# A change to a kernel

A Trainium2 kernel in raw Bass. Each change is traced through the code before it is run; then its result is given, and at the end why.

## The inputs

From the reference program:

~~~python
kernel_name = 'mk_perceiver_d2_seqx_r4_8350c2'
~~~

The reference program's inputs, by name, type and shape:

~~~text
x: float32 [32, 32, 256]
ctx_1024: float32 [32, 257, 256]
itok_BxS_8_8191: int32 [32, 32]
itok_BxS2_1_8191: int32 [32, 257]
mask_BxSxS2_if1: int32 [32, 32, 257]
L0_xattn_W_q: float32 [256, 256]
L0_xattn_W_k: float32 [256, 256]
L0_xattn_W_v: float32 [256, 256]
L0_xattn_W_o: float32 [256, 256]
L0_attn_w_qkv: float32 [256, 768]
L0_attn_b_qkv: float32 [768]
L0_attn_w_out: float32 [256, 256]
L0_attn_b_out: float32 [256]
L0_ffn_w_gate: float32 [768, 256]
L0_ffn_w_up: float32 [768, 256]
L0_ffn_w_down: float32 [256, 768]
L1_xattn_edge_index: int32 [2, 16]
L1_xattn_Wq: float32 [256, 256]
L1_xattn_bq: float32 [256]
L1_xattn_Wk: float32 [256, 256]
L1_xattn_bk: float32 [256]
L1_xattn_Wv: float32 [256, 256]
L1_xattn_bv: float32 [256]
L1_attn_lt_w_in: float32 [768, 256]
L1_attn_lt_b_in: float32 [768]
L1_attn_lt_w_out: float32 [256, 256]
L1_attn_lt_b_out: float32 [256]
L1_attn_st_w_in: float32 [768, 256]
L1_attn_st_b_in: float32 [768]
L1_attn_st_w_out: float32 [256, 256]
L1_attn_st_b_out: float32 [256]
L1_attn_protos: float32 [8, 256]
L1_attn_fus_w: float32 [256, 512]
L1_attn_fus_b: float32 [256]
L1_ffn_router_weight: float32 [256, 8]
L1_ffn_w1: float32 [8, 256, 704]
L1_ffn_w2: float32 [8, 352, 256]
~~~

## The kernel

This version passes the check below. Parts that the changes do not touch are left out, as marked.

~~~python
from contextlib import ExitStack
import numpy as np
import concourse.bass as bass
from concourse import mybir
F32 = mybir.dt.float32
I32 = mybir.dt.int32
BF16 = mybir.dt.bfloat16
ALU = mybir.AluOpType
ACT = mybir.ActivationFunctionType
AX = mybir.AxisListType
RMAX = bass.bass_isa.ReduceOp.max
NB, SQ, D, SK = 32, 32, 256, 257
NH, DH = 16, 16
P = 128
NT = NB * SQ // P
BT = P // SQ
KT = D // P
NG = NH // 4
# ... lines 19 to 21 left out
NE, FE = 8, 352
FCH = [(0, 128), (128, 128), (256, 96)]
T_ALL = NT * P
MB = (2 * T_ALL - NE) // P + NE
# ... lines 26 to 28 left out
LN_EPS = 1e-5
# ... lines 30 to 35 left out
NBLK = 3 * KT * FF // QB
def at_least(eng, sem, value):
    if isinstance(value, int) and value <= 0:
        return
    eng.wait_ge(sem, value)
def alone(eng, sem):
    eng.sem_inc(sem, 1)
class Steps:
    def __init__(self, sem):
        self.sem, self.base, self.n = sem, 0, 0
    def enter(self, i, first, per):
        self.start, self.per, self.first = self.base + self.n, per, first
        self.base, self.n = self.start + (i - first) * per, 0
    def leave(self, count):
        assert self.n == self.per, (self.n, self.per)
        self.base, self.n = self.start + count * self.per, 0
    def done(self, ins):
        ins.then_inc(self.sem, 1)
        self.n += 1
        return self.base + self.n
    def now(self):
        return self.base + self.n
    def link(self, eng, ins):
        eng.wait_ge(self.sem, self.done(ins))
# ... lines 60 to 68 left out
def build(nc, a, out):
    with ExitStack() as ctx:
        def sb(name, shape, dt=F32, where=ctx):
            return where.enter_context(nc.sbuf_tensor(name, shape, dt))
        def sem(name):
            return ctx.enter_context(nc.semaphore(name))
        psum = ctx.enter_context(nc.psum_tensor("psum", [P, 8, 512], F32))
        bank = [psum[:, i, :] for i in range(8)]
# ... lines 77 to 85 left out
        loaded = {name: sem("loaded_" + name) for name in GROUPS}
        x_loaded, stored = sem("x_loaded"), sem("stored")
        def run(phase):
            own = []
            def phase_sem(name):
                own.append(nc.alloc_semaphore(name=name))
# ... lines 92 to 106 left out
        self.headq = cst[:, C_HEADQ:C_HEADQ + P]
        self.head = cst[:, C_HEAD:C_HEAD + 4]
        self.row = cst[:, C_ROW:C_ROW + 4]
        self.eq = cst[:, C_EQ:C_EQ + SQ]
        self.causal = cst[:, C_CAUSAL:C_CAUSAL + SQ]
# ... lines 112 to 114 left out
        self.half = cst[:, C_HALF:C_HALF + 16]
        self.head8 = cst[:, C_HEAD8:C_HEAD8 + 8]
        self.quarter = cst[:, C_QUARTER:C_QUARTER + 4]
        self.ones = cst[:, C_ONES:C_ONES + SQ]
# ... lines 119 to 127 left out
        self.ones = cst[:, E_ONES:E_ONES + P]
# ... lines 129 to 136 left out
GROUPS = {
    "xattn": ("xa_q", "xa_k", "xa_v", "xa_o"),
    "ratio": ("ra_qkv", "ra_o", "ra_bqk", "ra_bv", "ra_bo"),
    "cross": ("cx_q", "cx_k", "cx_v", "cx_bq", "cx_bk", "cx_bv"),
    "segs": ("lt_qkv", "lt_o", "lt_bqk", "lt_bv", "lt_bo", "st_qkv", "st_o", "st_bqk", "st_bv", "st_bo",
             "protos", "fus", "fus_b"),
# ... lines 143 to 145 left out
def distance_attention(nc, a, sb_, sem, bank, c, cst, x, w, loaded, x_loaded, wn):
    with ExitStack() as own:
        def sb(name, shape, dt=F32):
            return sb_(name, shape, dt, own)
        PER = NBLK // (BT * (NT - 2))
# ... lines 151 to 161 left out
        bias = [sb(f"bias{i}", [P, NG, SK]) for i in range(2)]
        kT = [sb(f"kT{i}", [P, KT, SK]) for i in range(2)]
        v = [sb(f"v{b}", [P, 2, D]) for b in range(BT)]
        s_sb = [sb(f"s_sb{i}", [P, NG, SK]) for i in range(2)]
        prob = [sb(f"prob{i}", [P, NG, SK]) for i in range(2)]
        mx, negm = sb("mx", [P, BT, NG]), sb("negm", [P, BT, NG])
        esum, rden = [sb(f"esum{i}", [P, BT, NG]) for i in range(2)], sb("rden", [P, BT, NG])
        pT = [sb(f"pT{i}", [P, NG, 2, P]) for i in range(2)]
# ... lines 170 to 173 left out
        oT, xn, xT = sb("oT", [P, KT, P]), sb("xn", [P, D]), sb("xT", [P, KT, P])
        stat, mv, rstd = sb("stat", [P, 6]), sb("mv", [P, 2]), sb("rstd", [P, 1])
        veps = sb("veps", [P, 1])
# ... lines 177 to 180 left out
        st = Steps(sem("xa_dve_steps"))
        scales_ready, pool_steps = sem("scales_ready"), Steps(sem("xa_pool_steps"))
        pos_ready, round_set = sem("pos_ready"), sem("round_set")
        k_full, k_done = [sem("k0_full"), sem("k1_full")], [sem("k0_done"), sem("k1_done")]
        v_full, v_done = sem("v_full"), sem("v_done")
        misc_full, misc_done = sem("misc_full"), sem("misc_done")
        s_full, s_done, qbd_ready = sem("s_full"), sem("s_done"), sem("qbd_ready")
        negm_ready, p_ready = sem("negm_ready"), sem("p_ready")
        pt_full, pt_done = sem("pt_full"), [sem("pt0_done"), sem("pt1_done")]
        pv_done, keys_read = sem("pv_done"), sem("keys_read")
        var_ready, rstd_ready, xn_ready = sem("var_ready"), sem("rstd_ready"), sem("xn_ready")
        dist_ready, bias_ready = sem("dist_ready"), sem("bias_ready")
        last_ready, rden_ready, oT_ready = sem("last_ready"), sem("rden_ready"), sem("oT_ready")
# ... lines 194 to 203 left out
        with nc.Block() as block:
# ... lines 205 to 239 left out
                def root(t):
                    pool.wait_ge(var_ready, t + 1)
                    nc.gpsimd.tensor_tensor(rstd[:], veps[:], c.half[:, 0:1], ALU.pow).then_inc(rstd_ready, 1)
# ... lines 243 to 432 left out
            def _(dve):
                def norm_stats(t):
                    st.link(dve, nc.vector.bn_stats(stat[:], x[:, t, :]))
                    st.link(dve, nc.vector.bn_aggr(mv[:], stat[:]))
                    nc.vector.tensor_scalar(veps[:], mv[:, 1:2], LN_EPS, None, ALU.add).then_inc(var_ready, 1)
# ... lines 438 to 472 left out
                def copy_turned(n):
# ... lines 474 to 481 left out
                    nc.vector.tensor_tensor(
                        last_own[t % 2][:, :, b, :], prob[n % 2][:, :, SK - 1:SK].broadcast_to([P, NG, SQ]),
                        c.eq.unsqueeze(1).broadcast_to([P, NG, SQ]), ALU.mult).then_inc(last_ready, 1)
                def denominators(t):
                    dve.wait_ge(p_ready, 4 * BT * (t + 1))
# ... lines 487 to 489 left out
                    nc.vector.tensor_tensor(
                        rden_own[:], rden[:].rearrange("p b g -> p g b").unsqueeze(3).broadcast_to([P, NG, BT, SQ]),
                        c.eq.unsqueeze(1).unsqueeze(1).broadcast_to([P, NG, BT, SQ]), ALU.mult).then_inc(rden_ready, 1)
                def own_heads_of(i):
# ... lines 494 to 496 left out
                    mine = o_keys[:, b:b + 2, :, :].rearrange("p b j q -> p (b j) q")
# ... lines 498 to 507 left out
                def combine(t):
# ... lines 509 to 521 left out
                    dve.sem_inc(oT_ready, 1)
# ... lines 523 to 525 left out
                def scales(i):
                    at = slice(i * NBLK // 3, (i + 1) * NBLK // 3)
# ... lines 528 to 532 left out
                    nc.vector.reciprocal(wrecip[:, at], wscale[:, at]).then_inc(scales_ready, 1)
# ... lines 534 to 564 left out
def turn_tokens(nc, dst, src, c):
    for k in range(KT):
        ins = nc.tensor.transpose(dst[:, P * k:P * k + P], src[:, P * k:P * k + P], c.ident)
    return ins
def project_qk(nc, dst, weight, xT):
    for m in range(2 * KT):
        for k in range(KT):
            ins = nc.tensor.matmul(dst[:, P * m:P * m + P], weight[:, k, P * m:P * m + P], xT[:, k, :],
                                   start=(m == 0 and k == 0), stop=True, skip_group_check=True)
    return ins
def project_tokens(nc, dst, lhs_T, weight):
    n = weight.shape[1]
    for k in range(n):
        ins = nc.tensor.matmul(dst[:, 0:D], lhs_T[:, k, :], weight[:, k, :], start=(k == 0), stop=(k == n - 1))
    return ins
def spread_heads(eng, kbd, kT, head):
    src = kT[:].rearrange("p (b k) -> p b k", b=BT)
    return eng.tensor_tensor(kbd, src.unsqueeze(2).broadcast_to([P, BT, 4, SQ]),
                             head.unsqueeze(1).unsqueeze(3).broadcast_to([P, BT, 4, SQ]), ALU.mult)
def spread_batches(eng, vbd, v, c):
    each = [P, 2 * NG, 2, 32]
    return eng.tensor_tensor(vbd[:, :, :, 0:32], v[:].rearrange("p (n d) -> p n d", d=32).unsqueeze(2).broadcast_to(each),
                             c.pair.unsqueeze(1).unsqueeze(3).broadcast_to(each), ALU.mult)
def mark_batches(eng, vbd, c):
    return eng.tensor_copy(vbd[:, :, :, 32], c.pair.unsqueeze(1).broadcast_to([P, 2 * NG, 2]))
def per_batch(nc, dst, left, right, col, first):
    for m in range(KT):
        for b in range(BT):
            for f in range(2):
                lo, at = 64 * f, col + P * m
                ins = nc.tensor.matmul(dst[SQ * b:SQ * b + SQ, f, at:at + P], left(lo, m, b), right(lo, m, b),
                                       start=first and m == 0, stop=True, skip_group_check=True)
    return ins
def tokens(xT):
    return lambda lo, m, b: xT[lo:lo + 64, m, SQ * b:SQ * b + SQ]
def heads_apart(bd):
    return lambda lo, m, b: bd[lo:lo + 64, m, b, :, :].rearrange("p h k -> p (h k)")
def in_banks(scores):
    return scores[:].rearrange("p (f n) k -> p f (n k)", f=2)
def weigh_values(nc, dst, pT, vbd, c):
    for i in range(NG):
        for pair in range(2):
            for two in range(2):
                rows, n = slice(64 * pair, 64 * pair + 64), 4 * i + 2 * two
                ins = nc.tensor.matmul(
                    dst[64 * two:64 * two + 64, pair, :].rearrange("p (b n) -> p b n", b=2)[:, :, 33 * i:33 * i + 33],
                    pT[rows, n:n + 2, :].rearrange("p h q -> p (h q)"),
                    vbd[rows, 2 * (2 * (i % 2) + i // 2) + two, :, :], start=(i == 0), stop=True,
                    skip_group_check=True)
    return ins
def turn_blocks(nc, pT, prob):
    return nc.vector.transpose(pT[:].rearrange("p n q -> p (n q)"), prob[:].rearrange("p n k -> p (n k)"))
def shares(src):
    return src[:].rearrange("p j (b n) -> p (j b) n", b=2)[:, :, 0:33 * NG].rearrange("p b (i n) -> p i b n", i=NG)
def own_heads(nc, o, src, rden):
    for h in range(4):
        own, at = slice(SQ * h, SQ * h + SQ), DH * (h % 2)
        ins = nc.vector.tensor_tensor(
            o[own, :].rearrange("p (b i d) -> p i b d", b=BT, i=NG),
            shares(src)[own, :, :, at:at + DH],
            rden[own, :].rearrange("p (i b) -> p i b", b=BT).unsqueeze(3).broadcast_to([SQ, NG, BT, DH]), ALU.mult)
    return ins
def to_features(nc, oT, o):
    return nc.vector.transpose(oT[:].rearrange("p j (b q) -> p b j q", b=BT),
                               o[:].rearrange("p (b j n) -> p b j n", b=BT, j=2))
def slots(eng, step, steps=None, per=None):
    for u in (-2, -1, 0):
        step(u)
    with eng.Fori(1, NT - 3) as u:
        if steps:
            steps.enter(u, 1, per)
        step(u)
        if steps:
            steps.leave(NT - 4)
    for u in range(NT - 3, NT + 1):
        step(u)
def there(u, count=NT):
    return not isinstance(u, int) or 0 <= u < count
def ratio_attention(nc, a, sb_, sem, psum, bank, c, x, w, loaded):
    with ExitStack() as own:
        def sb(name, shape, dt=F32):
# ... lines 646 to 865 stand in the diff
            return sb_("ff_" + name, shape, dt, own)
        def fsem(name):
            return sem("ff_" + name)
        T = NT * P
        stats, mv = sb("stats", [P, NT, 6]), sb("mv", [P, NT, 2])
        veps, rstd = sb("veps", [P, NT]), sb("rstd", [P, NT])
        xn, xT = sb("xn", [P, NT, D]), sb("xT", [P, KT, T])
        gate, up, sig = sb("gate", [P, FT, T]), sb("up", [P, FT, T]), sb("sig", [P, FT, T])
        X, G, U, H, O = range(5)
        peak, top = sb("peak", [P, 5, 2 * FT]), sb("top", [P, 5])
        topall, scale, inv = sb("topall", [P, 5]), sb("scale", [P, 5]), sb("inv", [P, 5])
        w_gate_T, w_up_T = sb("w_gate_T", [P, KT, FF]), sb("w_up_T", [P, KT, FF])
        w_down_T = sb("w_down_T", [P, FT, D])
        st = Steps(fsem("dve_steps"))
        wt_full, wt_done = fsem("wt_full"), fsem("wt_done")
        pool_steps = Steps(fsem("pool_steps"))
        veps_ready, rstd_ready = fsem("veps_ready"), fsem("rstd_ready")
        top_ready, topall_ready = [fsem(f"top_ready{i}") for i in range(5)], [fsem(f"topall_ready{i}") for i in range(5)]
        xn_ready, xT_full, xT_done = fsem("xn_ready"), fsem("xT_full"), fsem("xT_done")
# ... lines 885 to 887 left out
        h_1, h_ready, o_1, o_ready, y_full = fsem("h_1"), fsem("h_ready"), fsem("o_1"), fsem("o_ready"), fsem("y_full")
        act_steps, round_by = Steps(fsem("act_steps")), sb("round_by", [P, 1])
        round_set = fsem("round_set")
        def turned(copy, n):
# ... lines 892 to 897 left out
        with nc.Block() as block:
            @block.gpsimd
            def _(pool):
                pool.wait_ge(veps_ready, 1)
                nc.gpsimd.tensor_tensor(rstd[:], veps[:], c.half[:, 0:NT], ALU.pow).then_inc(rstd_ready, 1)
# ... lines 903 to 924 left out
            def _(act):
                for n in range(9):
                    act.wait_ge(wt_full, n + 1)
                    turned(nc.scalar.copy, n).then_inc(wt_done, 1)
                for i in range(NT // 2):
                    act.wait_ge(xT_full, i + 1)
                    src = bank[i % 2][:].rearrange("p (j k t) -> p j k t", j=2, k=KT)
                    for j in range(2):
                        at = P * (2 * i + j)
                        ins = nc.scalar.copy(xT[:, :, at:at + P], src[:, j, :, :])
                    ins.then_inc(xT_done, 1)
                act.wait_ge(round_set, 1)
                for n in range(4 * FT):
# ... lines 938 to 940 left out
                    nc.scalar.copy(dst[:, m, 512 * h:512 * h + 512], bank[2 + n % 6][:]).then_inc(gu_done, 1)
                    if n >= 2 * FT and h == 1:
                        act.wait_ge(gate_ready, m + 1)
                        act_steps.link(act, nc.scalar.activation(sig[:, m, :], gate[:, m, :], ACT.Sigmoid))
                        nc.scalar.activation(sig[:, m, :], sig[:, m, :], ACT.Identity, bias=round_by[:],
                                             scale=65536.0).then_inc(sig_ready, 1)
# ... lines 947 to 958 left out
            def _(pe):
# ... lines 960 to 971 left out
                for i in range(NT // 2):
                    pe.wait_ge(xn_ready, i + 1)
# ... lines 974 to 976 left out
                    ins.then_inc(xT_full, 1)
                pe.wait_ge(xT_done, NT // 2)
# ... lines 979 to 988 left out
                for t in range(NT):
                    if t % (NT // 4) == 0:
                        pe.wait_ge(o_ready, FT * (4 * t // NT + 1))
# ... lines 992 to 994 left out
                    ins.then_inc(y_full, 1)
            @block.vector
            def _(dve):
# ... lines 998 to 1004 left out
                nc.vector.tensor_scalar(veps[:], mv[:, :, 1], LN_EPS, None, ALU.add).then_inc(veps_ready, 1)
                dve.wait_ge(rstd_ready, 1)
# ... lines 1007 to 1010 left out
                def scales(i, n):
                    nc.vector.tensor_reduce(top[:, i:i + 1], peak[:, i, 0:n], AX.X, ALU.max).then_inc(top_ready[i], 1)
# ... lines 1013 to 1015 left out
                    nc.vector.reciprocal(inv[:, i:i + 1], scale[:, i:i + 1]).then_inc(scale_set[i], 1)
# ... lines 1017 to 1024 left out
                dve.wait_ge(scale_set[X], 1)
# ... lines 1026 to 1060 left out
def two_stage(eng, step, steps=None, per=None):
# ... lines 1062 to 1073 left out
        def sb(name, shape, dt=F32):
            return sb_("cx_" + name, shape, dt, own)
# ... lines 1076 to 1078 left out
        xn, xT = sb("xn", [P, D]), sb("xT", [P, KT, P])
        stat, mv, veps, rstd = sb("stat", [P, 6]), sb("mv", [P, 2]), sb("veps", [P, 1]), sb("rstd", [P, 1])
# ... lines 1081 to 1084 left out
        mx, nb = sb("mx", [P, 1]), sb("nb", [P, 1])
        raw, esum, rden = sb("raw", [P, SK]), sb("esum", [P, 1]), sb("rden", [P, 1])
        prob, plast = sb("prob", [P, SK]), sb("plast", [P, BT])
        pT, plT = sb("pT", [P, 2, P]), sb("plT", [BT, P])
        mix, mixT, y = sb("mix", [P, D]), sb("mixT", [P, KT, P]), sb("y", [P, D])
        x_bank, q_bank, k_bank, s_bank, p_bank, a_bank, y_bank, mixT_bank = bank[0:8]
        st = Steps(csem("dve_steps"))
        passed_dve, passed_sp = csem("passed_dve"), csem("passed_sp")
# ... lines 1093 to 1095 left out
        var_ready, rstd_ready, xn_ready = csem("var_ready"), csem("rstd_ready"), csem("xn_ready")
        xT_full, xT_done, q_full, q_done = csem("xT_full"), csem("xT_done"), csem("q_full"), csem("q_done")
        k_full, k_done, qb_ready = csem("k_full"), csem("k_done"), csem("qb_ready")
        s_full, nb_ready, e_ready = csem("s_full"), csem("nb_ready"), csem("e_ready")
        p_ready, p_full, p_done = csem("p_ready"), csem("p_full"), csem("p_done")
        a_full, a_done, y_full, y_done = csem("a_full"), csem("a_done"), csem("y_full"), csem("y_done")
# ... lines 1102 to 1124 left out
                def step(u):
                    if there(u + 2):
                        pool.wait_ge(var_ready, u + 3)
                        nc.gpsimd.tensor_tensor(rstd[:], veps[:], c.half[:, 0:1], ALU.pow).then_inc(rstd_ready, 1)
# ... lines 1129 to 1271 left out
def segment_attention(nc, a, sb_, sem, psum, bank, c, x, w, loaded, ex):
    with ExitStack() as own:
        def sb(name, shape, dt=F32):
            return sb_("sg_" + name, shape, dt, own)
        def gsem(name):
            return sem("sg_" + name)
        U = 2 * NT
        kinds = ("lt", "st")
        xn, xT = [sb(f"xn{i}", [P, D]) for i in range(2)], sb("xT", [P, NT, KT, P])
        stat, mv = sb("stat", [P, 6]), [sb(f"mv{i}", [P, 2]) for i in range(2)]
        veps, rstd = [sb(f"veps{i}", [P, 1]) for i in range(2)], [sb(f"rstd{i}", [P, 1]) for i in range(2)]
        qT, kT = [sb(f"qT{i}", [P, KT, P]) for i in range(2)], sb("kT", [P, KT, P])
        kbd = [sb(f"kbd{i}", [P, KT, BT, 4, SQ]) for i in range(2)]
        v, vbd = sb("v", [P, D]), [sb(f"vbd{i}", [P, 2 * NG, 2, 33]) for i in range(2)]
        score, prob = [sb(f"score{i}", [P, NH, SQ]) for i in range(2)], [sb(f"prob{i}", [P, NH, SQ]) for i in range(2)]
        pT, mx = [sb(f"pT{i}", [P, NH, SQ]) for i in range(2)], sb("mx", [P, NH])
        o_own, sums, rden = sb("o_own", [P, D]), sb("sums", [P, NG * BT]), sb("rden", [P, NG * BT])
        o, oT = sb("o", [P, D]), [[sb(f"oT{s}{i}", [P, KT, P]) for i in range(2)] for s in range(2)]
# ... lines 1290 to 1293 left out
        shut, ones = sb("shut", [P, SQ]), sb("ones", [P, P])
        wide, fold = sb("wide", [P, 2 * KT, P]), sb("fold", [P, KT, D])
        row, column = sb("row", [P, D]), sb("column", [P, KT])
        s_banks, qk_bank, o_banks = psum[:, 0:2, :], bank[3], psum[:, 5:7, :]
        f_bank, v_bank, y_bank = bank[2], bank[4], bank[7]
# ... lines 1299 to 1302 left out
        st = Steps(gsem("dve_steps"))
        var_ready, rstd_ready, xn_ready = gsem("var_ready"), gsem("rstd_ready"), gsem("xn_ready")
        consts_set, marked = gsem("consts_set"), gsem("marked")
# ... lines 1306 to 1336 left out
                def root(t):
                    pool.wait_ge(var_ready, t + 1)
                    nc.gpsimd.tensor_tensor(rstd[t % 2][:], veps[t % 2][:], c.half[:, 0:1], ALU.pow) \
                        .then_inc(rstd_ready, 1)
# ... lines 1341 to 1504 left out
                def norm_stats(t):
                    i = t % 2
                    st.link(dve, nc.vector.bn_stats(stat[:], x[:, t, :]))
                    at_least(dve, xn_ready, t - 1)
                    st.link(dve, nc.vector.bn_aggr(mv[i][:], stat[:]))
                    nc.vector.tensor_scalar(veps[i][:], mv[i][:, 1:2], LN_EPS, None, ALU.add).then_inc(var_ready, 1)
                def norm_apply(t):
                    i = t % 2
                    dve.wait_ge(rstd_ready, t + 1)
                    at_least(dve, f_full, f_use["xT", t - 2] if t > 1 else 0)
                    nc.vector.tensor_scalar(xn[i][:], x[:, t, :], mv[i][:, 0:1], rstd[i][:], ALU.subtract, ALU.mult) \
                        .then_inc(xn_ready, 1)
# ... lines 1517 to 1613 left out
def experts(nc, a, sb_, sem, bank, c, x, w, loaded, ex, stored, out):
    with ExitStack() as own:
        def sb(name, shape, dt=F32):
            return sb_("ex_" + name, shape, dt, own)
# ... lines 1618 to 1620 left out
        PAIRS = 2 * NT
        RING = 4
# ... lines 1623 to 1664 left out
        with nc.Block() as block:
# ... lines 1666 to 1817 left out
            def _(dve):
# ... lines 1819 to 1837 left out
                nc.vector.tensor_tensor(logit[:], logits3, over(most), ALU.subtract).then_inc(sub_ready, 1)
# ... lines 1839 to 1855 left out
                nc.vector.tensor_tensor(route[:], prob[:], both[:], ALU.mult).then_inc(route_ready, 1)
# ... lines 1857 to 1876 left out
                wide = [P, PAIRS, MB + 1]
# ... lines 1878 to 1935 left out
def _by_head(weight):
    wt = np.asarray(weight).reshape(KT, 2, 4, DH, -1)
    return np.ascontiguousarray(wt.transpose(2, 0, 3, 1, 4).reshape(P, 2, -1))
# ... lines 1939 to 1941 left out
def _column(vector):
    return np.ascontiguousarray(np.asarray(vector).reshape(-1, P).T)
def _constants():
# ... lines 1945 to 1954 left out
    ratio = 2.0 ** (-8.0 / NH)
# ... lines 1956 to 1982 left out
def kernel(**inputs):
# ... lines 1984 to 1987 left out
    host = {
        "cst": _constants(),
        "x": i["x"].reshape(NT, P, D).transpose(1, 0, 2),
        "ctx_T": ctx.transpose(0, 2, 1).reshape(NB, KT, P, SK).transpose(0, 2, 1, 3),
        "ctx": ctx,
        "ctx_rows": ctx[:, SK - 1, :].reshape(NT, BT, D),
        "ctx_last_T": ctx[:, SK - 1, :].T.reshape(KT, P, NB).transpose(1, 0, 2),
        "qpos_T": i["itok_BxS_8_8191"].T,
        "kpos": i["itok_BxS2_1_8191"],
        "mask": i["mask_BxSxS2_if1"],
# ... lines 1998 to 2004 stand in the diff
        "w_down": i["L0_ffn_w_down"].reshape(KT, P, FF).transpose(1, 0, 2).reshape(P, -1, QB),
        "cx_q": _blocks(i["L1_xattn_Wq"]), "cx_k": _plain(i["L1_xattn_Wk"]), "cx_v": _blocks(i["L1_xattn_Wv"]),
        "cx_bq": _column(i["L1_xattn_bq"]), "cx_bk": _column(i["L1_xattn_bk"]), "cx_bv": i["L1_xattn_bv"],
        "lt_qkv": _blocks(i["L1_attn_lt_w_in"]), "lt_o": _to_heads(i["L1_attn_lt_w_out"]),
        "lt_bqk": _column(i["L1_attn_lt_b_in"][:2 * D]), "lt_bv": _by_head(i["L1_attn_lt_b_in"][2 * D:]),
        "lt_bo": _column(i["L1_attn_lt_b_out"]),
        "st_qkv": _blocks(i["L1_attn_st_w_in"]), "st_o": _by_head(i["L1_attn_st_w_out"].T),
        "st_bqk": _column(i["L1_attn_st_b_in"][:2 * D]), "st_bv": _by_head(i["L1_attn_st_b_in"][2 * D:]),
        "st_bo": _column(i["L1_attn_st_b_out"]),
# ... lines 2014 to 2033 left out
~~~

## The check

Each version is built for the chip and then run in the instruction-level simulator with its race detector on. The run must end, and the outputs must be finite and agree with the reference within bounds. A version can fail by a data race, a semaphore race, a deadlock, NaN or inf, wrong values, a read of memory that it has not written, or a refusal by the build. The simulator fills memory that was never written with NaN and refuses most reads of bytes that still belong to an earlier tile. The race detector takes semaphore waits and drains, with what follows from them, as order. Queue order serves between TensorE's matmuls and transposes, except in the row-tile case below; on another engine it does not order a compute instruction's write after an earlier compute instruction's read, whatever the distance. It also counts as data races, when nothing orders them, two engines on one PSUM bank and 32-partition quadrant, reads included; two matmuls from different row tiles of one tiling mode into one bank and quadrant; and two Pool instructions in which different Q7 cores both read or both write the same 16 partitions, the cores being counted from each operand's start partition. A wait on an engine's compute instruction covers its earlier compute instructions. Most reads of SBUF or PSUM bytes last written under another tensor's name are refused, padding included.

## Change 1, to the kernel above

~~~diff
--- before.py
+++ after.py
@@ -646,220 +646,235 @@
             return sb_("ra_" + name, shape, dt, own)
         def rsem(name):
             return sem("ra_" + name)
-        xn, xT = sb("xn", [P, D]), sb("xT", [P, KT, P])
-        stat, mv, veps, rstd = sb("stat", [P, 6]), sb("mv", [P, 2]), sb("veps", [P, 1]), sb("rstd", [P, 1])
-        bq2, q_norm = sb("bq2", [P, KT]), sb("q_norm", [P, NH])
-        qm2T, q2T, kT = sb("qm2T", [P, KT, P]), sb("q2T", [P, KT, P]), sb("kT", [P, P])
-        kbd, k2bd = sb("kbd", [P, KT, BT, 4, SQ]), sb("k2bd", [P, KT, BT, 4, SQ])
-        v, vbd = sb("v", [P, D]), sb("vbd", [P, 2 * NG, 2, 33])
-        num, den, prob = (sb(name, [P, NH, SQ]) for name in ("num", "den", "prob"))
-        square, dot = sb("square", [P, NH, SQ]), sb("dot", [P, NH, SQ])
-        mx, rden = sb("mx", [P, NH]), sb("rden", [P, NG * BT])
-        pT, o, oT = sb("pT", [P, NH, SQ]), sb("o", [P, D]), sb("oT", [P, KT, P])
+        xn, xT = [sb(f"xn{i}", [P, D]) for i in range(2)], [sb(f"xT{i}", [P, KT, P]) for i in range(3)]
+        stat, mv = sb("stat", [P, 6]), [sb(f"mv{i}", [P, 2]) for i in range(2)]
+        veps, rstd = [sb(f"veps{i}", [P, 1]) for i in range(2)], [sb(f"rstd{i}", [P, 1]) for i in range(2)]
+        bq2, wide, row = sb("bq2", [P, KT]), sb("wide", [P, KT, P]), sb("row", [P, D])
+        qm2T, q2T = [sb(f"qm2T{i}", [P, KT, P]) for i in range(2)], [sb(f"q2T{i}", [P, KT, P]) for i in range(2)]
+        kT = sb("kT", [P, KT, P])
+        kbd, k2bd = ([sb(f"{name}{i}", [P, KT, BT, 4, SQ]) for i in range(2)] for name in ("kbd", "k2bd"))
+        v, vbd = sb("v", [P, D]), [sb(f"vbd{i}", [P, 2 * NG, 2, 33]) for i in range(2)]
+        square, inverse, num, prob, pT = ([sb(f"{name}{i}", [P, NH, SQ]) for i in range(2)]
+                                          for name in ("square", "inverse", "num", "prob", "pT"))
+        mx, sums, rden = sb("mx", [P, NH]), sb("sums", [P, NG * BT]), sb("rden", [P, NG * BT])
+        o_own, o, oT = sb("o_own", [P, D]), sb("o", [P, D]), [sb(f"oT{i}", [P, KT, P]) for i in range(2)]
         s_banks, x_bank, qk_bank, v_bank, o_banks, y_bank = psum[:, 0:2, :], *bank[2:5], psum[:, 5:7, :], bank[7]
-        q_sums = v_bank[:, D:D + NH]
-        st, pst = Steps(rsem("dve_steps")), Steps(rsem("pool_steps"))
-        passed_dve, passed_pool, passed_pe = rsem("passed_dve"), rsem("passed_pool"), rsem("passed_pe")
+        st = Steps(rsem("dve_steps"))
+        consts_set, marked, row_full, row_ready = rsem("consts_set"), rsem("marked"), rsem("row_full"), rsem("row_ready")
         var_ready, rstd_ready, xn_ready = rsem("var_ready"), rsem("rstd_ready"), rsem("xn_ready")
-        xT_full, xT_done, qk_full = rsem("xT_full"), rsem("xT_done"), rsem("qk_full")
-        k_ready, qk_done = rsem("k_ready"), rsem("qk_done")
-        kbd_ready, k2_ready = [rsem("kbd0_ready"), rsem("kbd1_ready")], rsem("k2_ready")
-        bias_of_head = sb("bias_of_head", [P, 4])
+        xT_full, xT_done, qk_full, qk_done = rsem("xT_full"), rsem("xT_done"), rsem("qk_full"), rsem("qk_done")
+        k_ready, q2_ready, kbd_ready, k2_ready = rsem("k_ready"), rsem("q2_ready"), rsem("kbd_ready"), rsem("k2_ready")
         v_full, v_done, vbd_ready = rsem("v_full"), rsem("v_done"), rsem("vbd_ready")
-        s_full, s_read, sub_ready, p_ready = rsem("s_full"), rsem("s_read"), rsem("sub_ready"), rsem("p_ready")
-        pT_ready, o_full, o_done = rsem("pT_ready"), rsem("o_full"), rsem("o_done")
-        oT_ready, y_full, y_done = rsem("oT_ready"), rsem("y_full"), rsem("y_done")
-        den_ready, inverse_ready = rsem("den_ready"), rsem("inverse_ready")
+        s_full, s_read, inverse_ready = rsem("s_full"), rsem("s_read"), rsem("inverse_ready")
         ratio_ready, masked_ready = rsem("ratio_ready"), rsem("masked_ready")
-        bias_added, consts_set = rsem("bias_added"), rsem("consts_set")
-        marked = rsem("marked")
+        sub_ready, p_ready, pT_ready = rsem("sub_ready"), rsem("p_ready"), rsem("pT_ready")
+        o_full, o_read, o_ready, oT_ready = rsem("o_full"), rsem("o_read"), rsem("o_ready"), rsem("oT_ready")
+        y_full, y_done, bias_added = rsem("y_full"), rsem("y_done"), rsem("bias_added")
+        FIRST = -4
         with nc.Block() as block:
             @block.gpsimd
             def _(pool):
-                def root(n):
-                    pool.wait_ge(var_ready, n + 1)
-                    nc.gpsimd.tensor_tensor(rstd[:], veps[:], c.half[:, 0:1], ALU.pow).then_inc(rstd_ready, 1)
-                def step(u):
-                    if there(u + 3):
-                        root(u + 3)
+                pool.wait_ge(loaded["ratio"], 16 * len(GROUPS["ratio"]))
+                for i in range(2):
+                    mark_batches(nc.gpsimd, vbd[i], c).then_inc(marked, 1)
+                pool.wait_ge(marked, 2)
+                for u in range(FIRST, NT + 1):
+                    if there(u + 4):
+                        pool.wait_ge(var_ready, u + 5)
+                        nc.gpsimd.tensor_tensor(rstd[u % 2][:], veps[u % 2][:], c.half[:, 0:1], ALU.pow) \
+                            .then_inc(rstd_ready, 1)
                     if there(u + 2):
-                        pool.wait_ge(k_ready, u + 3)
-                        at_least(pool, s_full, u + 2)
-                        alone(pool, passed_pool)
-                        spread_heads(nc.gpsimd, kbd[:, 0, :, :, :], kT, c.head).then_inc(kbd_ready[0], 1)
-                        pool.wait_ge(xn_ready, u + 3)
-                        alone(pool, passed_pool)
-                        nc.gpsimd.tensor_tensor(x[:, u + 2, :], x[:, u + 2, :], w["ra_bo"][:], ALU.add) \
-                            .then_inc(bias_added, 1)
+                        n = u + 2
+                        pool.wait_ge(k_ready, n + 1)
+                        at_least(pool, s_full, n - 1)
+                        for m in range(KT):
+                            ins = spread_heads(nc.gpsimd, kbd[n % 2][:, m, :, :, :], kT[:, m, :], c.head)
+                        ins.then_inc(kbd_ready, 1)
+                        pool.wait_ge(xn_ready, n + 1)
+                        pool.wait_ge(row_ready, 1)
+                        nc.gpsimd.tensor_tensor(x[:, n, :], x[:, n, :], row[:], ALU.add).then_inc(bias_added, 1)
                     if there(u + 1):
-                        pool.wait_ge(inverse_ready, u + 2)
-                        at_least(pool, p_ready, u + 1)
-                        nc.gpsimd.tensor_tensor(num[:], square[:], den[:], ALU.mult).then_inc(ratio_ready, 1)
-                        pool.wait_ge(ratio_ready, u + 2)
-                        nc.gpsimd.tensor_tensor(num[:], num[:], c.causal.unsqueeze(1).broadcast_to([P, NH, SQ]),
-                                                ALU.add).then_inc(masked_ready, 1)
-                        pool.wait_ge(v_done, u + 2)
-                        at_least(pool, o_full, u + 1)
-                        alone(pool, passed_pool)
-                        spread_batches(nc.gpsimd, vbd, v, c).then_inc(vbd_ready, 1)
-                pool.wait_ge(loaded["ratio"], 16 * len(GROUPS["ratio"]))
-                mark_batches(nc.gpsimd, vbd, c).then_inc(marked, 1)
-                pool.wait_ge(marked, 1)
-                root(0)
-                slots(pool, step)
+                        n = u + 1
+                        pool.wait_ge(v_done, n + 1)
+                        at_least(pool, o_full, n - 1)
+                        spread_batches(nc.gpsimd, vbd[n % 2], v, c).then_inc(vbd_ready, 1)
+                        pool.wait_ge(s_read, n + 1)
+                        pool.wait_ge(inverse_ready, n + 1)
+                        at_least(pool, p_ready, n - 1)
+                        nc.gpsimd.tensor_tensor(num[n % 2][:], square[n % 2][:], inverse[n % 2][:], ALU.mult) \
+                            .then_inc(ratio_ready, 1)
+                        pool.wait_ge(ratio_ready, n + 1)
+                        nc.gpsimd.tensor_tensor(num[n % 2][:], num[n % 2][:],
+                                                c.causal.unsqueeze(1).broadcast_to([P, NH, SQ]), ALU.add) \
+                            .then_inc(masked_ready, 1)
             @block.scalar
             def _(act):
                 act.wait_ge(loaded["ratio"], 16 * len(GROUPS["ratio"]))
                 act.wait_ge(consts_set, 1)
-                def step(u):
+                for u in range(FIRST, NT + 1):
+                    if there(u - 1):
+                        n = u - 1
+                        act.wait_ge(o_full, n + 1)
+                        at_least(act, o_ready, n)
+                        nc.scalar.copy(sums[:].rearrange("p (i b) -> p i b", b=BT), shares(o_banks)[:, :, :, 32])
+                        for h in range(4):
+                            mine, at = slice(SQ * h, SQ * h + SQ), DH * (h % 2)
+                            ins = nc.scalar.copy(o_own[mine, :].rearrange("p (b i d) -> p i b d", b=BT, i=NG),
+                                                 shares(o_banks)[mine, :, :, at:at + DH])
+                        ins.then_inc(o_read, 1)
+                    if there(u + 3):
+                        n = u + 3
+                        act.wait_ge(xT_full, n + 1)
+                        at_least(act, v_full, n - 2)
+                        nc.scalar.copy(xT[n % 3][:], x_bank[:, 0:D].rearrange("p (k t) -> p k t", k=KT)) \
+                            .then_inc(xT_done, 1)
+                    if there(u):
+                        act.wait_ge(sub_ready, u + 1)
+                        at_least(act, pT_ready, u - 1)
+                        nc.scalar.activation(prob[u % 2][:], num[u % 2][:], ACT.Exp).then_inc(p_ready, 1)
+                    if there(u + 2):
+                        n = u + 2
+                        act.wait_ge(qk_full, n + 1)
+                        at_least(act, kbd_ready, n)
+                        for m in range(KT):
+                            at = P * (KT + m)
+                            ins = nc.scalar.activation(kT[:, m, :], qk_bank[:, at:at + P], ACT.Identity,
+                                                       bias=w["ra_bqk"][:, KT + m:KT + m + 1])
+                        ins.then_inc(k_ready, 1)
+                        at_least(act, s_full, n - 1)
+                        for m in range(KT):
+                            at = P * m
+                            nc.scalar.activation(q2T[n % 2][:, m, :], qk_bank[:, at:at + P], ACT.Square,
+                                                 bias=w["ra_bqk"][:, m:m + 1])
+                            ins = nc.scalar.activation(qm2T[n % 2][:, m, :], qk_bank[:, at:at + P], ACT.Identity,
+                                                       bias=bq2[:, m:m + 1], scale=-2.0)
+                        ins.then_inc(qk_done, 1)
                     if there(u + 1):
                         n = u + 1
                         act.wait_ge(s_full, n + 1)
-                        at_least(act, ratio_ready, n)
-                        at_least(act, den_ready, n)
-                        nc.scalar.activation(in_banks(square), s_banks[:, :, 0:D], ACT.Square, scale=0.5)
-                        nc.scalar.copy(in_banks(dot), s_banks[:, :, 0:D]).then_inc(s_read, 1)
+                        at_least(act, ratio_ready, n - 1)
+                        nc.scalar.activation(in_banks(square[n % 2]), s_banks[:, :, 0:D], ACT.Square, scale=0.5) \
+                            .then_inc(s_read, 1)
+                        act.wait_ge(v_full, n + 1)
+                        at_least(act, vbd_ready, n)
+                        nc.scalar.copy(v[:], v_bank[:, 0:D]).then_inc(v_done, 1)
                     if there(u + 2):
                         n = u + 2
-                        act.wait_ge(xT_full, n + 1)
-                        at_least(act, v_full, n)
-                        nc.scalar.copy(xT[:], x_bank[:, 0:D].rearrange("p (k t) -> p k t", k=KT)).then_inc(xT_done, 1)
-                    if there(u):
-                        act.wait_ge(sub_ready, u + 1)
-                        at_least(act, pT_ready, u)
-                        nc.scalar.activation(prob[:], num[:], ACT.Exp).then_inc(p_ready, 1)
-                    if there(u + 2):
-                        n = u + 2
-                        act.wait_ge(qk_full, n + 1)
-                        at_least(act, s_full, n)
-                        at = P * KT
-                        nc.scalar.activation(kT[:], qk_bank[:, at:at + P], ACT.Identity,
-                                             bias=w["ra_bqk"][:, KT:KT + 1]).then_inc(k_ready, 1)
-                        for h in range(4):
-                            ins = nc.scalar.activation(
-                                kbd[:, 1, :, h, :], qk_bank[:, at + P:at + 2 * P].rearrange("p (b k) -> p b k", b=BT),
-                                ACT.Identity, bias=bias_of_head[:, h:h + 1], scale=c.head[:, h:h + 1])
-                        ins.then_inc(kbd_ready[1], 1)
-                        for m in range(KT):
-                            at = P * m
-                            nc.scalar.activation(qm2T[:, m, :], qk_bank[:, at:at + P], ACT.Identity,
-                                                 bias=bq2[:, m:m + 1], scale=-2.0)
-                            ins = nc.scalar.activation(q2T[:, m, :], qk_bank[:, at:at + P], ACT.Square,
-                                                       bias=w["ra_bqk"][:, m:m + 1])
-                        ins.then_inc(qk_done, 1)
-                    if there(u + 2):
-                        n = u + 2
-                        for m in (1, 0):
-                            act.wait_ge(kbd_ready[m], n + 1)
-                            ins = nc.scalar.activation(k2bd[:, m, :, :, :], kbd[:, m, :, :, :], ACT.Square)
-                        ins.then_inc(k2_ready, 1)
-                slots(act, step)
+                        act.wait_ge(kbd_ready, n + 1)
+                        nc.scalar.activation(k2bd[n % 2][:], kbd[n % 2][:], ACT.Square).then_inc(k2_ready, 1)
             @block.tensor
             def _(pe):
                 pe.wait_ge(loaded["ratio"], 16 * len(GROUPS["ratio"]))
-                def step(u):
-                    if there(u + 1):
-                        n = u + 1
-                        pe.wait_ge(kbd_ready[0], n + 1)
-                        pe.wait_ge(kbd_ready[1], n + 1)
-                        pe.wait_ge(qk_done, n + 1)
-                        at_least(pe, den_ready, n)
-                        alone(pe, passed_pe)
-                        ones = lambda lo, m, b: c.ones[lo:lo + 64, :]
-                        per_batch(nc, s_banks, tokens(qm2T), heads_apart(kbd), 0, True)
-                        pe.wait_ge(k2_ready, n + 1)
-                        alone(pe, passed_pe)
-                        per_batch(nc, s_banks, ones, heads_apart(k2bd), D, False).then_inc(s_full, 1)
-                        at_least(pe, v_done, n)
-                        project_tokens(nc, v_bank, xT, w["ra_qkv"][:, :, 2 * D:3 * D])
-                        for m in range(KT):
-                            ins = nc.tensor.matmul(q_sums.rearrange("p (f m h) -> p f m h", f=2, m=KT)[:, :, m, :],
-                                                   q2T[:, m, :], c.head8, start=False, stop=True,
-                                                   skip_group_check=True)
-                        ins.then_inc(v_full, 1)
-                    if there(u + 2):
-                        n = u + 2
+                pe.wait_ge(consts_set, 1)
+                for k in range(KT):
+                    ins = nc.tensor.matmul(y_bank[:, 0:D], wide[:, k, :], w["ra_o"][:, k, :], start=(k == 0),
+                                           stop=(k == KT - 1))
+                ins.then_inc(row_full, 1)
+                ones = lambda lo, m, b: c.ones[lo:lo + 64, :]
+                heads = lambda lo, m, b: c.headq[lo:lo + 64, :]
+                for u in range(FIRST, NT + 1):
+                    if there(u + 3):
+                        n = u + 3
                         pe.wait_ge(xn_ready, n + 1)
-                        at_least(pe, o_done, n - 2)
-                        turn_tokens(nc, x_bank, xn, c).then_inc(xT_full, 1)
-                    if there(u - 1):
-                        pe.wait_ge(oT_ready, u)
-                        at_least(pe, y_done, u - 1)
-                        project_tokens(nc, y_bank, oT, w["ra_o"]).then_inc(y_full, 1)
+                        at_least(pe, xT_done, n)
+                        turn_tokens(nc, x_bank, xn[n % 2], c).then_inc(xT_full, 1)
                     if there(u + 2):
                         n = u + 2
                         pe.wait_ge(xT_done, n + 1)
                         at_least(pe, qk_done, n)
-                        project_qk(nc, qk_bank, w["ra_qkv"], xT).then_inc(qk_full, 1)
+                        project_qk(nc, qk_bank, w["ra_qkv"], xT[n % 3]).then_inc(qk_full, 1)
+                    if there(u - 1):
+                        n = u - 1
+                        pe.wait_ge(oT_ready, n + 1)
+                        pe.wait_ge(row_ready, 1)
+                        at_least(pe, y_done, n)
+                        project_tokens(nc, y_bank, oT[n % 2], w["ra_o"]).then_inc(y_full, 1)
+                    if there(u + 1):
+                        n = u + 1
+                        pe.wait_ge(kbd_ready, n + 1)
+                        pe.wait_ge(qk_done, n + 1)
+                        at_least(pe, s_read, n)
+                        at_least(pe, inverse_ready, n)
+                        per_batch(nc, s_banks, tokens(qm2T[n % 2]), heads_apart(kbd[n % 2]), 0, True)
+                        per_batch(nc, s_banks, tokens(qm2T[n % 2]), heads_apart(kbd[n % 2]), D, False)
+                        pe.wait_ge(q2_ready, n + 1)
+                        per_batch(nc, s_banks, tokens(q2T[n % 2]), heads, D, False)
+                        pe.wait_ge(k2_ready, n + 1)
+                        per_batch(nc, s_banks, ones, heads_apart(k2bd[n % 2]), D, False).then_inc(s_full, 1)
+                        at_least(pe, v_done, n)
+                        project_tokens(nc, v_bank, xT[n % 3], w["ra_qkv"][:, :, 2 * D:3 * D]).then_inc(v_full, 1)
                     if there(u):
                         pe.wait_ge(pT_ready, u + 1)
                         pe.wait_ge(vbd_ready, u + 1)
-                        at_least(pe, o_done, u)
-                        weigh_values(nc, o_banks, pT, vbd, c).then_inc(o_full, 1)
-                for u in range(-2, NT + 1):
-                    step(u)
+                        at_least(pe, o_read, u)
+                        weigh_values(nc, o_banks, pT[u % 2], vbd[u % 2], c).then_inc(o_full, 1)
             @block.vector
             def _(dve):
+                flat = [P, NH, SQ]
                 def norm_stats(n):
+                    i = n % 2
                     st.link(dve, nc.vector.bn_stats(stat[:], x[:, n, :]))
-                    alone(dve, passed_dve)
-                    st.link(dve, nc.vector.bn_aggr(mv[:], stat[:]))
-                    nc.vector.tensor_scalar(veps[:], mv[:, 1:2], LN_EPS, None, ALU.add).then_inc(var_ready, 1)
+                    at_least(dve, xn_ready, n - 1)
+                    st.link(dve, nc.vector.bn_aggr(mv[i][:], stat[:]))
+                    nc.vector.tensor_scalar(veps[i][:], mv[i][:, 1:2], LN_EPS, None, ALU.add).then_inc(var_ready, 1)
                 def norm_apply(n):
+                    i = n % 2
                     dve.wait_ge(rstd_ready, n + 1)
-                    at_least(dve, xT_full, n)
-                    nc.vector.tensor_scalar(xn[:], x[:, n, :], mv[:, 0:1], rstd[:], ALU.subtract, ALU.mult) \
+                    at_least(dve, xT_full, n - 1)
+                    nc.vector.tensor_scalar(xn[i][:], x[:, n, :], mv[i][:, 0:1], rstd[i][:], ALU.subtract, ALU.mult) \
                         .then_inc(xn_ready, 1)
-                flat = [P, NH, SQ]
-                def step(u):
-                    n = u + 1
+                def features(n):
+                    dve.wait_ge(o_read, n + 1)
+                    st.link(dve, nc.vector.reciprocal(rden[:], sums[:]))
+                    nc.vector.tensor_tensor(
+                        o[:].rearrange("p (b i d) -> p i b d", b=BT, i=NG),
+                        o_own[:].rearrange("p (b i d) -> p i b d", b=BT, i=NG),
+                        rden[:].rearrange("p (i b) -> p i b", b=BT).unsqueeze(3).broadcast_to([P, NG, BT, DH]),
+                        ALU.mult).then_inc(o_ready, 1)
+                    dve.wait_ge(o_ready, n + 1)
+                    at_least(dve, y_full, n - 1)
+                    to_features(nc, oT[n % 2], o).then_inc(oT_ready, 1)
+                def off_maximum(n):
+                    here = num[n % 2]
+                    dve.wait_ge(masked_ready, n + 1)
+                    st.link(dve, nc.vector.tensor_reduce(mx[:], here[:], AX.X, ALU.max))
+                    nc.vector.tensor_tensor(here[:], here[:], mx[:].unsqueeze(2).broadcast_to(flat), ALU.subtract) \
+                        .then_inc(sub_ready, 1)
+                dve.wait_ge(loaded["ratio"], 16 * len(GROUPS["ratio"]))
+                st.done(nc.vector.tensor_copy(wide[:], w["ra_bv"][:].broadcast_to([P, KT, P])))
+                st.link(dve, nc.vector.tensor_scalar(bq2[:], w["ra_bqk"][:, 0:KT], -2.0, None, ALU.mult))
+                dve.sem_inc(consts_set, 1)
+                for u in range(FIRST, NT + 1):
+                    if there(u + 4):
+                        norm_stats(u + 4)
+                    if u == FIRST:
+                        dve.wait_ge(row_full, 1)
+                        nc.vector.tensor_tensor(row[:], y_bank[:, 0:D], w["ra_bo"][:], ALU.add).then_inc(row_ready, 1)
+                    if there(u - 1):
+                        features(u - 1)
                     if there(u):
-                        dve.wait_ge(masked_ready, u + 1)
-                        st.link(dve, nc.vector.tensor_reduce(mx[:], num[:], AX.X, ALU.max))
-                        nc.vector.tensor_tensor(num[:], num[:], mx[:].unsqueeze(2).broadcast_to(flat), ALU.subtract) \
-                            .then_inc(sub_ready, 1)
-                    if there(u + 3):
-                        norm_stats(u + 3)
+                        off_maximum(u)
+                    if there(u + 4):
+                        norm_apply(u + 4)
+                    if there(u + 2):
+                        n = u + 2
+                        dve.wait_ge(qk_done, n + 1)
+                        nc.vector.tensor_scalar(q2T[n % 2][:], q2T[n % 2][:], 1e-6 / DH, None, ALU.add) \
+                            .then_inc(q2_ready, 1)
                     if there(u):
                         dve.wait_ge(p_ready, u + 1)
-                        at_least(dve, o_full, u)
-                        alone(dve, passed_dve)
-                        turn_blocks(nc, pT, prob).then_inc(pT_ready, 1)
-                    if there(n):
-                        dve.wait_ge(v_full, n + 1)
-                        at_least(dve, vbd_ready, n)
-                        st.link(dve, nc.vector.tensor_scalar(q_norm[:], q_sums, 1e-6, None, ALU.add))
-                        dve.wait_ge(s_read, n + 1)
-                        at_least(dve, ratio_ready, n)
-                        nc.vector.tensor_tensor(in_banks(den), s_banks[:, :, D:2 * D], in_banks(dot), ALU.add) \
-                            .then_inc(den_ready, 1)
-                        dve.wait_ge(den_ready, n + 1)
-                        st.link(dve, nc.vector.tensor_tensor(den[:], den[:], q_norm[:].unsqueeze(2).broadcast_to(flat),
-                                                             ALU.add))
-                        nc.vector.tensor_tensor(v[:], v_bank[:, 0:D], w["ra_bv"][:], ALU.add).then_inc(v_done, 1)
-                    if there(n):
-                        nc.vector.reciprocal(den[:], den[:]).then_inc(inverse_ready, 1)
+                        at_least(dve, o_full, u - 1)
+                        turn_blocks(nc, pT[u % 2], prob[u % 2]).then_inc(pT_ready, 1)
                     if there(u - 1):
-                        dve.wait_ge(y_full, u)
-                        dve.wait_ge(bias_added, u)
-                        nc.vector.tensor_tensor(x[:, u - 1, :], y_bank[:, 0:D], x[:, u - 1, :], ALU.add) \
-                            .then_inc(y_done, 1)
-                    if there(u + 3):
-                        norm_apply(u + 3)
-                    if there(u):
-                        dve.wait_ge(o_full, u + 1)
-                        st.link(dve, nc.vector.reciprocal(rden[:].rearrange("p (i b) -> p i b", b=BT), shares(o_banks)[:, :, :, 32]))
-                        own_heads(nc, o, o_banks, rden).then_inc(o_done, 1)
-                        dve.wait_ge(o_done, u + 1)
-                        at_least(dve, y_full, u)
-                        alone(dve, passed_dve)
-                        to_features(nc, oT, o).then_inc(oT_ready, 1)
-                dve.wait_ge(loaded["ratio"], 16 * len(GROUPS["ratio"]))
-                nc.vector.tensor_scalar(bias_of_head[:], c.head, w["ra_bqk"][:, KT + 1:KT + 2], None, ALU.mult)
-                nc.vector.tensor_scalar(bq2[:], w["ra_bqk"][:, 0:KT], -2.0, None, ALU.mult).then_inc(consts_set, 1)
-                norm_stats(0)
-                norm_apply(0)
-                slots(dve, step, steps=st, per=2 + 1 + 1 + 1 + 1)
+                        n = u - 1
+                        dve.wait_ge(y_full, n + 1)
+                        dve.wait_ge(bias_added, n + 1)
+                        nc.vector.tensor_tensor(x[:, n, :], y_bank[:, 0:D], x[:, n, :], ALU.add).then_inc(y_done, 1)
+                    if there(u + 1):
+                        n = u + 1
+                        dve.wait_ge(s_full, n + 1)
+                        at_least(dve, ratio_ready, n - 1)
+                        nc.vector.reciprocal(in_banks(inverse[n % 2]), s_banks[:, :, D:2 * D]).then_inc(inverse_ready, 1)
 def quantised_ffn(nc, a, sb_, sem, bank, c, x, wn):
     with ExitStack() as own:
         def sb(name, shape, dt=F32):
@@ -1998,7 +2013,7 @@
         "xa_q": _blocks(i["L0_xattn_W_q"]), "xa_k": _blocks(i["L0_xattn_W_k"]),
         "xa_v": _blocks(i["L0_xattn_W_v"]), "xa_o": _blocks(i["L0_xattn_W_o"]),
         "ra_qkv": _plain(i["L0_attn_w_qkv"]), "ra_o": _by_head(i["L0_attn_w_out"]),
-        "ra_bqk": _column(i["L0_attn_b_qkv"][:2 * D]), "ra_bv": i["L0_attn_b_qkv"][2 * D:],
+        "ra_bqk": _column(i["L0_attn_b_qkv"][:2 * D]), "ra_bv": _by_head(i["L0_attn_b_qkv"][2 * D:]),
         "ra_bo": i["L0_attn_b_out"],
         "w_gate": i["L0_ffn_w_gate"].reshape(FT, P, D).transpose(1, 0, 2).reshape(P, -1, QB),
         "w_up": i["L0_ffn_w_up"].reshape(FT, P, D).transpose(1, 0, 2).reshape(P, -1, QB),
~~~

### Trace

1. The hunks, in order.
- Allocations: `xn`, `mv`, `veps`, `rstd`, `qm2T`, `q2T`, `kbd`, `k2bd`, `vbd`, `square`, `inverse`, `num`, `prob`, `pT`, `oT` become pairs, and `xT` becomes three. `den`, `dot`, `q_norm` and `bias_of_head` go; `wide`, `row`, `sums` and `o_own` arrive.
- Semaphores: `passed_*`, `den_ready` and `o_done` go; `row_full`, `row_ready`, `q2_ready`, `o_read` and `o_ready` arrive.
- Pool: unrolled loop from -4 to 8; it spreads both halves of kbd, and adds `row` to x.
- ACT: copies o_banks (5, 6) to `sums` and `o_own`, evacuates v, and reads banks 0 and 1 once with Square.
- PE: forms `row` in bank 7; the whole denominator is accumulated in columns 256 to 511 of banks 0 and 1.
- DVE: adds eps to q2T, and takes the reciprocal straight from banks 0 and 1.
- Host: `ra_bv` now goes through `_by_head`.

2. Space. kbd and k2bd hold 2*4*4*32*4 = 4096 bytes each, four of them 16 KiB; the five score pairs take 20 KiB. The phase's total is near 57 KiB against about 30 before, and its ExitStack is its own. The full sum needs left-out lines; nothing printed suggests that the limit is reached.

3. Bias algebra. `_by_head` on 256 values gives [128, 2, 1], the feature order of `ra_o`. `wide` is that broadcast to [128, 2, 128], so every row of bank 7 is bv times Wo. Softmax rows sum to 1, so adding it once per token is right. `st.done` then `st.link` waits for both constants before `dve.sem_inc(consts_set, 1)`. The load of `ra_bv` lies in lines left out.

4. Is bank 7 reused too early? DVE reads it and increments `row_ready`; PE has `pe.wait_ge(row_ready, 1)` before the first projection, and then `y_done`. Closed.

5. Denominator values. The first `per_batch` starts with `start=first and m == 0`, clearing each bank and quadrant once; by the Trainium skill's PSUM page, columns 256 onward then have clear bits, and the first flagless matmul overwrites. The sum is -2qk + q2 + k2. Each q2T feature gains 1e-6/16, which `headq` sums over 16 features to 1e-6. Half `lo` 64 goes to bank 1 and half 0 to bank 0, so row tiles stay in separate banks. The values hold.

6. Paired buffers, middle trip u = 3.
- norm_stats(7) writes mv[1] after xn_ready >= 6, so xn of token tile 5 is done. Apply waits xT_full >= 6.
- ACT writes xT[0] for n = 6 after v_full >= 4, so tile 3 has been read.
- kbd[1] for n = 5 waits s_full >= 4, covering tile 3; the Square into k2bd[1] follows ACT's own s_full >= 4.
- DVE changes q2T[1] after qk_done >= 6; PE waits q2_ready >= 6.
- square[0] for n = 4 waits ratio_ready >= 3, and inverse[0] waits the same; num[0] waits p_ready >= 3.
- vbd[0] waits o_full >= 3 and v waits vbd_ready >= 4.
All close.

7. Same-engine reuse on DVE: `o` is rewritten in `features(n)` after the transpose of n-1 read it. The `st.link` on the reciprocal waits for a later DVE instruction, which covers the transpose. `mx` is rewritten after `p_ready`, which implies that the previous subtraction finished. Closed.

8. ACT's o copies start at partitions 0, 32, 64, 96 and fill all 256 columns of `o_own`. PE waits `o_read >= u` before rewriting banks 5 and 6, and DVE no longer touches them. No second engine meets ACT there.

9. Deadlock at the first trips.
- u = -4: DVE sends consts_set, PE sends row_full, Pool sends rstd_ready 1, DVE sends xn_ready 1.
- u = -2: PE projects tile 0 after xT_done 1, ACT sends k_ready 1 and qk_done 1, Pool sends kbd_ready 1, ACT sends k2_ready 1, DVE sends q2_ready 1.
- u = -1: PE has all four and sends s_full 1 and v_full 1. ACT sends s_read 1 and DVE inverse_ready 1; Pool goes on to masked_ready 1.
- u = 0: sub_ready, p_ready, pT_ready and o_full reach 1. u = 1: o_read, then oT_ready, then y_full.
- Last, u = 8: only tile 7's features and projection remain, and every wait is for count 8.
No cycle shows.

10. Who else touches banks 0 and 1 while they are read? For tile 0 at u = -1 ACT has `act.wait_ge(s_full, n + 1)`, `at_least(act, ratio_ready, n - 1)`, then `nc.scalar.activation(in_banks(square[n % 2]), s_banks[:, :, 0:D], ...)`. DVE has `dve.wait_ge(s_full, n + 1)`, `at_least(dve, ratio_ready, n - 1)`, then `nc.vector.reciprocal(in_banks(inverse[n % 2]), s_banks[:, :, D:2 * D])`. Both wait for s_full 1 and nothing further, since ratio_ready is -1 there. The columns differ, but both span banks 0 and 1 on all four quadrants.

11. Could an indirect wait order the pair? DVE's earlier wait at u = -1 is qk_done 2; ACT issues that group before its Square, so it says nothing of the Square's completion. At u = 3 DVE waits sub-steps p_ready 4, y_full 3 and bias_added 3; ACT's Exp for u comes before the Square for tile 4, and the PE and Pool counts concern earlier tiles. In the other direction ACT's waits before the Square are s_full, ratio_ready n-1 and earlier ones; none needs inverse_ready for tile n. Pool's `s_read` and `inverse_ready` waits join the two only afterwards, as do PE's. The old text had `dve.wait_ge(s_read, n + 1)` before its DVE read of these banks, and the new block lacks it. The pair is unordered for all eight tiles.

12. The Trainium skill's PSUM page counts a ScalarE read against a VectorE read on one bank and quadrant as a collision, disjoint columns included; the check does so too.

13. Weighing: the buffers, values and progress all trace through. The single fault is the ACT Square beside the DVE reciprocal on banks 0 and 1, unordered from the first tile on, with both released by the same PE increment. The forecast is a reported data race through a PSUM bank conflict.

Verdict before the run: it fails with a data race (chance of passing: 4 in 100).

### Result

The version failed with a data race.

~~~text
PsumBankConflict: PSUM bank conflict (core 0): DVE READ(psum) and the earlier Activation READ(psum) both use PSUM bank 0, partitions 0-31, and nothing orders them: the earlier instruction is Activation instruction #282 and engine DVE is only synchronized with Activation instructions through #281.
Prior Instruction I-4299 : ACT Activation wait:S[ra_s_full]>=1 out=[dt.float32@ra_square0_set:[[512, 128], [1, 512]]] in=[dt.float32@psum_set:[[4096, 128], [512, 2], [1, 256]], 0, 0.5, 0] func=ActivationFunctionType.Square  update:S[ra_s_read]++1
Current Instruction I-5436 : DVE Reciprocal wait:S[ra_s_full]>=1 out=[dt.float32@ra_inverse0_set:[[512, 128], [1, 512]]] in=[dt.float32@psum_set+256:[[4096, 128], [512, 2], [1, 256]]]  update:S[ra_inverse_ready]++1
~~~

## Trying a fix

Steps 10 and 11 found this fault. I-4299 is the Activation `Square` and I-5436 the DVE `Reciprocal`; both wait only for `ra_s_full` >= 1, and DVE knows Activation through #281, not #282. The reciprocal must wait for `s_read`.

~~~diff
--- before.py
+++ after.py
@@ -874,4 +874,5 @@
                         n = u + 1
                         dve.wait_ge(s_full, n + 1)
+                        dve.wait_ge(s_read, n + 1)
                         at_least(dve, ratio_ready, n - 1)
                         nc.vector.reciprocal(in_banks(inverse[n % 2]), s_banks[:, :, D:2 * D]).then_inc(inverse_ready, 1)
~~~

The count `s_read` >= n + 1 completes the Square of tile n before the reciprocal starts. The next Square follows through PE, which waits for `inverse_ready` before it refills the banks. No cycle arises: the Square needs only PE's `s_full` and earlier DVE work, such as `sub_ready` of the same trip. The rotations and the other banks trace as ordered. A hidden fault in values or space in left-out lines is the remaining risk. Chance of passing: 88 in 100.

The patched version passed the check.

The run confirms that the wait orders the two reads for every tile, with no second fault; the patched version was not run on a chip. The patch cures the fault. It gives up any overlap of Square and reciprocal, and makes the kept `s_full` wait redundant. The forecast's "needs only PE's `s_full` and earlier DVE work" is false: `at_least(act, ratio_ready, n - 1)` waits for Pool, and so does ACT's earlier `kbd_ready` wait. An `inverse_ready` wait before the Square is another place to mend.

## Why change 1 failed

Two engines may not be in one PSUM bank and 32-partition quadrant at once, even when both read and their columns are disjoint. That is the check's rule, and the Trainium skill's PSUM page measured ScalarE-read with VectorE-read there as `PSUM_COLLISION` with mostly wrong data. Before the change `dve.wait_ge(s_read, n + 1)` kept the reads apart. A chip would be harmed whenever the reads overlap, which the shared release makes likely (not run).

The trace in hindsight. Steps 10 to 12 decided it, and the first message confirms the first-tile pair.

Step 9 is false in "every wait is for count 8". At u = 8 there are also `at_least(act, o_ready, n)` at 7, `at_least(dve, y_full, n - 1)` at 6, `at_least(pe, y_done, n)` at 7 and `row_ready` at 1. It is also false that only tile 7's features and projection remain there: ACT's copies out of banks 5 and 6 and the last addition into x remain too. Its finding of no cycle is unaffected.

Step 1 is false in naming `inverse` among the buffers that become pairs: it is new, and the old code formed the reciprocal in `den`.

Step 11 is incomplete in giving qk_done 2 as DVE's earlier wait at u = -1. DVE also waits there for xn_ready 2, rstd_ready 4 and xT_full 2. None of these implies that the Square of tile 0 has finished, so the step's conclusion holds.

Step 3 left the load of `ra_bv` to unprinted lines, step 2's limit rests on them too, and step 5 took `headq`'s contents on trust. The patched version keeps the bias route, the buffers and the `headq` matmul, and it passed, so those doubts close for the simulator.

To carry over. When a change rewrites an access to a PSUM bank, check that semaphore waits or drains, with what follows from them, direct or through other engines, order it against every other engine's access to the same bank and 32-partition quadrant, reads included. Disjoint columns do not make the pair safe, and a shared wait on the matmul does not order it.
